# Linear-attention plus top-2 mixture-of-experts block with layer norms and residuals

A Trainium2 kernel in raw Bass, and a series of changes to it. Each change is traced through the code, then its result is given.

The kernel normalises 128-token tiles, forms queries, keys and values by split-precision matmuls, and routes each token to two experts. Pool gathers the routed rows into `gathered`. PE transposes them and runs up and down products per step, and the scalar and vector engines apply GELU, multiply and evacuate. Pool scatters the results to `y_rows`, while expert 0 runs over all tokens. Attention work is cut into pieces placed in `pieces_at` among the expert steps, using `bank_x`, `bank_a` and a `state` built from `bank_y`. Every cross-engine order is an explicit semaphore count, and `acc` collects all sums before it is stored.

## The inputs

The reference program's inputs, by name, type and shape:

~~~text
L0_attn_x: float32 [2, 1024, 128]
L0_attn_gamma: float32 [128]
L0_attn_beta: float32 [128]
L0_attn_Wqkv: float32 [128, 384]
L0_attn_Wout: float32 [128, 128]
L0_ffn_Wg: float32 [8, 128]
L0_ffn_W1: float32 [8, 128, 512]
L0_ffn_W2: float32 [8, 256, 128]
~~~

## The kernel

This version passes the check below. Parts that the changes do not touch are left out, as marked.

~~~python
from contextlib import ExitStack
import concourse.bass as bass
from concourse import mybir
F32 = mybir.dt.float32
F32R = mybir.dt.float32r
F16 = mybir.dt.float16
BF16 = mybir.dt.bfloat16
I32 = mybir.dt.int32
ALU = mybir.AluOpType
ACT = mybir.ActivationFunctionType
AX = mybir.AxisListType
P = 128
LN_EPS = 1e-5
DENOM_EPS = 1e-6
HEADS = 16
TOP_K = 2
CAPACITY_FACTOR = 1.25
GROUP = 4
DENSE = 1
EARLY = 2
DENSE_AFTER = (7,7)
ATT_FROM = 36
ATT_EVERY = 2
GATHERS_AHEAD = 5
W1_EARLY = 2
LO_EARLY = 2
EARLY_SUMS = 2
KV_LAG = 8
SLOTS_AT = 6
LIST_AT = 2
PRE_POOL = 2
DROPPED = 8192.0
PARTS = ((0, 3), (3, 2))
def moe_attention_block(nc, x, gamma, beta, wqkv, wout, wg_t, w1, w2, out):
    B, L, D = x.shape
    N = B * L
    E, _, F2 = w1.shape
    F = F2 // 2
    T = N // P
    G = T // GROUP
    TB = L // P
    CAP = int(N * TOP_K * CAPACITY_FACTOR / E)
    ST = CAP // P
    R = E - DENSE
    RT = R * ST
    HD = D // HEADS
    FC = F // P
    QKV = 3 * D
    KVW = D + HEADS
    assert D == P and CAP % P == 0 and sum(n for _, n in PARTS) == ST and N <= 2048 and FC == 2
    routed_steps = [(e, j0, nj) for e in range(DENSE, E) for j0, nj in PARTS]
    all_token_steps = [(e, g * GROUP, GROUP, None) for e in range(DENSE) for g in range(G)]
    steps = []
    for r, (e, j0, nj) in enumerate(routed_steps):
        steps.append((e, j0, nj, r))
# ... lines 56 to 59 left out
    S = len(steps)
    step_of_routed = [s for s in range(S) if steps[s][3] is not None]
    dense_steps = [s for s in range(S) if steps[s][3] is None]
    U = T // 2
    KT = TOP_K * T
    pieces = [[("queries", g)] for g in range(G)]
    for u in range(U + 2):
        pieces.append(([("transposes", u - 1)] if 0 <= u - 1 < U else [])
# ... lines 68 to 73 left out
    for i, piece in enumerate(pieces):
        i = ATT_FROM + i * ATT_EVERY
        pieces_at.setdefault(spots[i] if i < len(spots) else "end", []).extend(piece)
    sum_tiles, sums_with = [], {}
    def note_sum(name, tiles):
        sum_tiles.append(tiles)
        sums_with[name] = len(sum_tiles)
    for s, c in chunks:
        assert not pieces_at.get((s, c, 0)) or s >= EARLY_SUMS + EARLY
        if c == 0 and EARLY_SUMS <= s < EARLY_SUMS + EARLY:
            for j in range(GROUP):
                note_sum(("early", s - EARLY_SUMS), (all_token_steps[s - EARLY_SUMS][1] + j,))
        for kind, u in pieces_at.get((s, c, 0), []) + pieces_at.get((s, c, 1), []):
            if kind == "projection":
                note_sum((kind, u), (2 * u, 2 * u + 1))
        if s >= 1 and c == FC - 1 and steps[s - 1][3] is None:
            for j in range(GROUP):
                note_sum(("step", s - 1), (steps[s - 1][1] + j,))
    for kind, u in pieces_at.get("end", []):
        if kind == "projection":
            note_sum((kind, u), (2 * u, 2 * u + 1))
    assert steps[-1][1] == T - GROUP and steps[-1][3] is None
    for t in range(0, T, 2):
# ... lines 97 to 99 left out
        for k in range(TOP_K):
            note_sum(("fetched", t, k), (t,))
    def earlier_sum(index, tiles):
        return max([i + 1 for i in range(index) if set(sum_tiles[i]) & set(tiles)], default=0)
    x_tiles = x.rearrange("b (t p) d -> p (b t) d", p=P)
    out_tiles = out.rearrange("b (t p) d -> p (b t) d", p=P)
    xn_rows = nc.dram_tensor("xn_rows", [N, D], F32).ap()
    y_rows = nc.dram_tensor("y_rows", [TOP_K * N + R * CAP, D], F32).ap()
    xn_rows_tiles = xn_rows.rearrange("(t p) d -> p t d", p=P)
    y_rows_tiles = y_rows[0:TOP_K * N, :].rearrange("(t p) d -> p t d", p=P)
    with ExitStack() as ctx:
        def sb(name, shape, dt=F32):
            return ctx.enter_context(nc.sbuf_tensor(name, shape, dt))
        def sem(name):
            return ctx.enter_context(nc.semaphore(name))
# ... lines 115 to 207 left out
        bank_x = [ctx.enter_context(nc.psum_tensor(f"bank_x{i}", [P, 512], F32)) for i in range(2)]
        bank_h = [ctx.enter_context(nc.psum_tensor(f"bank_h{i}", [P, 512], F32)) for i in range(4)]
        bank_y = ctx.enter_context(nc.psum_tensor("bank_y", [P, 512], F32))
        bank_a = ctx.enter_context(nc.psum_tensor("bank_a", [P, 512], F32))
# ... lines 212 to 248 left out
        list_ready = sem("list_ready")
        target_ready = sem("target_ready")
        zeros_ready = sem("zeros_ready")
        gates_ready = sem("gates_ready")
# ... lines 253 to 260 left out
        pre_late_ready = sem("pre_late_ready")
        val_ready = sem("val_ready")
        exp_ready = sem("exp_ready")
        qk_ready = sem("qk_ready")
        kv_added = sem("kv_added")
        qT_raw = sem("qT_raw")
        qT_ready = sem("qT_ready")
        state_ready = sem("state_ready")
        att_raw = sem("att_raw")
        att_ready = sem("att_ready")
# ... lines 271 to 287 left out
        pool_added = sem("pool_added")
        weighted_ready = sem("weighted_ready")
        block = ctx.enter_context(nc.Block())
        @block.sync
        def _(sp):
            for g in range(G):
                sp.dma_start(xs[:, g * GROUP:(g + 1) * GROUP, :],
                             x_tiles[:, g * GROUP:(g + 1) * GROUP, :]).then_inc(x_in[g], 16)
            for i in range(E // 2):
                sp.dma_start(w1_raw[:, 2 * i:2 * i + 2, :],
                             w1[2 * i:2 * i + 2].rearrange("e p n -> p e n")).then_inc(w1_in[i], 16)
                if i == 0:
                    sp.dma_start(w2_sb[:, 0:2, :, :],
                                 w2[0:2].rearrange("e (c p) d -> p e c d", p=P)).then_inc(w2_in[0], 16)
            sp.dma_start(w2_sb[:, 2:E, :, :],
                         w2[2:E].rearrange("e (c p) d -> p e c d", p=P)).then_inc(w2_in[1], 16)
            sp.wait_ge(zeros_ready, 1)
            for k in range(TOP_K):
                sp.dma_start(y_rows_tiles[:, k * T:(k + 1) * T, :],
                             zeros[:, :].unsqueeze(1).broadcast_to((P, T, D))).then_inc(zeros_stored, 16)
            for g in range(G):
                sp.wait_ge(xn_ready, g + 1)
                sp.wait_ge(xn_act_ready, g + 1)
                sp.dma_start(xn_rows_tiles[:, g * GROUP:(g + 1) * GROUP, :],
                             xn[:, g * GROUP:(g + 1) * GROUP, :]).then_inc(xn_stored, 16)
            sp.wait_ge(y_stored, 16 * RT)
            for g in range(G):
                for k in range(TOP_K):
                    sp.dma_start(fetched[:, k, g * GROUP:(g + 1) * GROUP, :],
                                 y_rows_tiles[:, k * T + g * GROUP:k * T + (g + 1) * GROUP, :]
                                 ).then_inc(fetched_in[g], 16)
            for g in range(G):
                sp.wait_ge(acc_added, earlier_sum(len(sum_tiles), range(g * GROUP, (g + 1) * GROUP)))
                sp.wait_ge(pool_added, (g + 1) * TOP_K)
                sp.dma_start(out_tiles[:, g * GROUP:(g + 1) * GROUP, :],
                             acc[:, g * GROUP:(g + 1) * GROUP, :]).then_inc(out_stored, 16)
            sp.wait_ge(out_stored, 16 * G)
        @block.gpsimd
        def _(pool):
            count = [0]
            def link(ins):
                count[0] += 1
                ins.then_inc(pool_step, 1)
                pool.wait_ge(pool_step, count[0])
            link(nc.gpsimd.memset(ident[:], 0.0))
            nc.gpsimd.affine_select(out=ident[:], in_=ident[:], compare_op=ALU.not_equal, fill=1.0,
                                    base=0, pattern=[[-1, P]], channel_multiplier=1).then_inc(ident_ready, 1)
            link(nc.gpsimd.memset(earlier[:], 1.0))
            nc.gpsimd.affine_select(out=earlier[:], in_=earlier[:], compare_op=ALU.is_gt, fill=0.0,
                                    base=0, pattern=[[1, P]], channel_multiplier=-1)
            nc.gpsimd.memset(ones_bf[:], 1.0)
            link(nc.gpsimd.memset(head_cols[:], 1.0))
            link(nc.gpsimd.affine_select(out=head_cols[:], in_=head_cols[:], compare_op=ALU.is_ge, fill=0.0,
                                         base=0, pattern=[[-HD, HEADS]], channel_multiplier=1))
            link(nc.gpsimd.affine_select(out=head_cols[:], in_=head_cols[:], compare_op=ALU.is_ge, fill=0.0,
                                         base=HD - 1, pattern=[[HD, HEADS]], channel_multiplier=-1))
            nc.gpsimd.tensor_copy(head_block[:, :].rearrange("p (h c) -> p h c", h=HEADS),
                                  head_cols[:, :].unsqueeze(2).broadcast_to((P, HEADS, HD)))
            nc.gpsimd.iota(token_id[:], pattern=[[0, TOP_K], [P, T]], base=0, channel_multiplier=1,
                           allow_small_or_imprecise_dtypes=True)
            nc.gpsimd.memset(zeros[:], 0.0).then_inc(zeros_ready, 1)
            nc.gpsimd.iota(no_token[:], pattern=[[P, RT]], base=(TOP_K + 1) * N, channel_multiplier=1,
                           allow_small_or_imprecise_dtypes=True)
            nc.gpsimd.iota(rank[:], pattern=[[0, T], [-1, E]], base=E, channel_multiplier=0,
                           allow_small_or_imprecise_dtypes=True)
            link(nc.gpsimd.memset(first_slot[:], DROPPED))
            nc.gpsimd.iota(iota_tiles[:], pattern=[[1, RT], [0, KT]], base=0, channel_multiplier=0,
                           allow_small_or_imprecise_dtypes=True)
            nc.gpsimd.iota(iota_rows[:, :, :], pattern=[[1, P], [0, KT]], base=0, channel_multiplier=0,
# ... lines 357 to 359 left out
            def lower_w1(e):
                pool.wait_ge(w1_hi_ready, e + 1)
                nc.gpsimd.tensor_tensor(w1_lo[:, e, :], w1_raw[:, e, :], w1_hi[:, e, :].bitcast(F32),
                                        ALU.subtract).then_inc(w1_lo_ready, 1)
# ... lines 364 to 371 left out
            for t in range(PRE_POOL):
                pool.wait_ge(scaled_ready, t + 1)
                nc.gpsimd.tensor_tensor(pre[:, t, :], pre[:, t, :], bias[:, 0:2 * D],
                                        ALU.add).then_inc(pre_ready, 1)
            pool.wait_ge(xn_stored, 16 * G)
            pool.wait_ge(list_ready, 1)
            def gather(r):
                for n in range(r * ST, (r + 1) * ST):
                    nc.gpsimd.indirect_dma_start(
                        gathered[:, n, :], None, xn_rows,
                        bass.IndirectOffsetOnAxis(ap=slot_token[:, n:n + 1], axis=0),
                    ).then_inc(rows_in[r], 16)
            def scatter(r):
                if r == 0:
                    pool.wait_ge(zeros_stored, 16 * TOP_K)
                    pool.wait_ge(target_ready, 1)
                for i, (j0, nj) in enumerate(PARTS):
                    pool.wait_ge(y_evac, len(PARTS) * r + i + 1)
                    for n in range(r * ST + j0, r * ST + j0 + nj):
                        nc.gpsimd.indirect_dma_start(
                            y_rows, bass.IndirectOffsetOnAxis(ap=slot_target[:, n:n + 1], axis=0),
                            gathered[:, n, :], None,
                        ).then_inc(y_stored, 16)
            for r in range(R):
                gather(r)
# ... lines 397 to 410 left out
        def _(act):
# ... lines 412 to 416 left out
            def root(g):
                act.wait_ge(mv_ready, g + 1)
                nc.scalar.activation(std1[:, g * GROUP:(g + 1) * GROUP], mv[:, g * GROUP:(g + 1) * GROUP, 1],
                                     ACT.Sqrt, bias=eps[:, 0:1]).then_inc(std1_ready, 1)
            def normalise(g):
                act.wait_ge(nmi_ready, g + 1)
                for t in range(g * GROUP + 2, (g + 1) * GROUP):
                    ins = nc.scalar.activation(xn[:, t, :], xs[:, t, :], ACT.Identity, scale=inv1[:, t:t + 1],
                                               bias=nmi[:, t:t + 1])
                ins.then_inc(xn_act_ready, 1)
            def transposed(g):
                act.wait_ge(xT_raw, g + 1)
                nc.scalar.activation(xT[:, g * 512:(g + 1) * 512], bank_x[g % 2][:, :],
                                     ACT.Copy).then_inc(xT_ready, 1)
            def upper_transposed(g):
                act.wait_ge(xT_ready, g + 1)
                nc.scalar.activation(xT_hi[:, g * 512:(g + 1) * 512], xT[:, g * 512:(g + 1) * 512],
                                     ACT.Copy).then_inc(xT_hi_ready, 1)
            def upper_w1(i):
                act.wait_ge(w1_in[i], 16)
                for e in (2 * i, 2 * i + 1):
                    nc.scalar.activation(w1_hi[:, e, :], w1_raw[:, e, :], ACT.Copy).then_inc(w1_hi_ready, 1)
# ... lines 439 to 457 left out
            act.wait_ge(bias_raw, 1)
            nc.scalar.activation(bias[:, :], bank_a[:, 0:QKV], ACT.Copy).then_inc(bias_ready, 1)
            for i in range(EARLY):
                for c in range(FC):
# ... lines 462 to 467 left out
            def scaled_values(t):
                nc.scalar.activation(val[:, t, 0:D], bank_h[t % 4][:, 2 * D:QKV], ACT.Copy,
                                     scale=inv2[:, t:t + 1]).then_inc(val_ready, 1)
            for t in range(PRE_POOL):
                if t < EARLY:
                    act.wait_ge(early_down, t + 1)
                    nc.scalar.activation(y_early[:, t, :], bank_x[t][:, :], ACT.Copy).then_inc(early_y, 1)
                act.wait_ge(qkv_raw, t + 1)
                nc.scalar.activation(pre[:, t, :], bank_h[t % 4][:, 0:2 * D], ACT.Copy,
                                     scale=inv2[:, t:t + 1]).then_inc(scaled_ready, 1)
                scaled_values(t)
            for u in range(U):
                if 2 * u < PRE_POOL:
                    act.wait_ge(pre_ready, 2 * u + 2)
                else:
                    act.wait_ge(pre_late_ready, 2 * u + 2 - PRE_POOL)
                nc.scalar.activation(expo[:, 2 * u:2 * u + 2, :], pre[:, 2 * u:2 * u + 2, :], ACT.Exp)
                nc.scalar.activation(pre[:, 2 * u:2 * u + 2, :], pre[:, 2 * u:2 * u + 2, :],
                                     ACT.Relu).then_inc(exp_ready, 1)
                if 2 * u >= PRE_POOL:
                    scaled_values(2 * u)
                    scaled_values(2 * u + 1)
                if u == 1:
                    act.wait_ge(gap_ready, 1)
                    nc.scalar.activation(gap_exp[:, :], gap[:, :], ACT.Exp).then_inc(gap_exp_ready, 1)
            def attention_piece(kind, u):
                if kind == "queries":
                    act.wait_ge(qT_raw, u + 1)
                    nc.scalar.activation(qT[:, u * 512:(u + 1) * 512], bank_x[0][:, :],
                                         ACT.Copy).then_inc(qT_ready, 1)
                elif kind == "transposes":
                    act.wait_ge(attT_raw, u + 1)
                    if u >= 2:
                        act.wait_ge(proj_raw, u - 1)
                    nc.scalar.activation(attT[u % 2][:, :], bank_x[1][:, 0:2 * P],
                                         ACT.Copy).then_inc(attT_ready, 1)
            def split_gathered(s):
                r = steps[s][3]
                cols = steps[s][2] * P
                act.wait_ge(xg_raw, r + 1)
                if r >= 2:
                    act.wait_ge(up_done, FC * (step_of_routed[r - 2] + 1))
                nc.scalar.activation(xg_hi[r % 2][:, 0:cols], bank_x[0][:, 0:cols],
                                     ACT.Copy).then_inc(xg_hi_ready, 1)
            def evacuate(s):
                r = steps[s][3]
                if r is None:
                    return
                nj = steps[s][2]
                act.wait_ge(down_done, s + 1)
                n = (steps[s][0] - DENSE) * ST + steps[s][1]
                nc.scalar.activation(gathered[:, n:n + nj, :],
                                     bank_y[:, 0:nj * P].rearrange("p (j d) -> p j d", d=D),
                                     ACT.Copy).then_inc(y_evac, 1)
            act.wait_ge(early_hid, FC * EARLY)
            if steps[0][3] is not None:
                split_gathered(0)
            nc.scalar.activation(unused_gelu[:, :], eps[:, :], ACT.Gelu)
            for s in range(S):
                cols = steps[s][2] * P
                for c in range(FC):
                    i = FC * s + c
                    for piece in pieces_at.get((s, c, 0), []):
                        attention_piece(*piece)
                    act.wait_ge(up_done, i + 1)
                    if i >= 2:
                        act.wait_ge(hid_ready, i - 1)
                    nc.scalar.activation(gelu[i % 2][:, 0:cols], bank_h[2 * c][:, 0:cols],
                                         ACT.Gelu).then_inc(gelu_ready, 1)
                    if c == 0 and s + 1 < S and steps[s + 1][3] is not None:
                        split_gathered(s + 1)
                    for piece in pieces_at.get((s, c, 1), []):
                        attention_piece(*piece)
                    if c == 0 and s == hurried:
                        evacuate(s - 1)
                if s >= 1 and s != hurried:
                    evacuate(s - 1)
            evacuate(S - 1)
            for piece in pieces_at.get("end", []):
                attention_piece(*piece)
            act.wait_ge(gates_ready, TOP_K)
            for g in range(G):
                act.wait_ge(fetched_in[g], 16 * TOP_K)
                for k in range(TOP_K):
                    for t in range(g * GROUP + 1, (g + 1) * GROUP, 2):
                        ins = nc.scalar.activation(fetched[:, k, t, :], fetched[:, k, t, :], ACT.Copy,
                                                   scale=gate_routed[k][:, t:t + 1])
                    ins.then_inc(weighted_ready, 1)
        @block.vector
        def _(dve):
            count = [0]
            def link(ins):
                count[0] += 1
                ins.then_inc(dve_step, 1)
                dve.wait_ge(dve_step, count[0])
            nc.vector.memset(eps[:], LN_EPS).then_inc(eps_ready, 1)
            nc.vector.memset(val[:, :, D:D + 2], 1.0)
            def statistics(g):
                dve.wait_ge(x_in[g], 16)
                for t in range(g * GROUP, (g + 1) * GROUP):
                    ins = nc.vector.bn_stats(stats[:, t, :], xs[:, t, :])
                link(ins)
                for t in range(g * GROUP, (g + 1) * GROUP):
                    ins = nc.vector.bn_aggr(mv[:, t, :], stats[:, t, :])
                ins.then_inc(mv_ready, 1)
            def normalise(g):
                t0, t1 = g * GROUP, (g + 1) * GROUP
                dve.wait_ge(std1_ready, g + 1)
                link(nc.vector.reciprocal(inv1[:, t0:t1], std1[:, t0:t1]))
                nc.vector.scalar_tensor_tensor(nmi[:, t0:t1], mv[:, t0:t1, 0], -1.0, inv1[:, t0:t1],
                                               ALU.mult, ALU.mult).then_inc(nmi_ready, 1)
                for t in range(t0, t0 + 2):
                    ins = nc.vector.tensor_scalar(xn[:, t, :], xs[:, t, :], mv[:, t, 0:1], inv1[:, t:t + 1],
                                                  ALU.subtract, ALU.mult)
                ins.then_inc(xn_ready, 1)
# ... lines 583 to 594 left out
            def first_sum(g):
                dve.wait_ge(xn_ready, g + 1)
                dve.wait_ge(xn_act_ready, g + 1)
                nc.vector.tensor_tensor(acc[:, g * GROUP:(g + 1) * GROUP, :], xs[:, g * GROUP:(g + 1) * GROUP, :],
                                        xn[:, g * GROUP:(g + 1) * GROUP, :], ALU.add).then_inc(acc_ready, 1)
# ... lines 600 to 613 left out
            def over_experts(ap):
                return ap.unsqueeze(2).broadcast_to((P, T, E))
# ... lines 616 to 631 left out
            def early_hidden(i):
                for c in range(FC):
                    dve.wait_ge(early_gelu, FC * i + c + 1)
                    nc.vector.tensor_tensor(hid[i % 2][:, c, :], gelu[c][:, :], bank_h[2 * c + 1][:, :],
                                            ALU.mult).then_inc(early_hid, 1)
# ... lines 637 to 664 left out
            def queries_keys(u):
                dve.wait_ge(exp_ready, u + 1)
                nc.vector.scalar_tensor_tensor(pre[:, 2 * u:2 * u + 2, :], expo[:, 2 * u:2 * u + 2, :], 1.0,
                                               pre[:, 2 * u:2 * u + 2, :], ALU.min, ALU.add).then_inc(qk_ready, 1)
            dve.wait_ge(bias_ready, 1)
            for t in range(PRE_POOL, T):
                if t == PRE_POOL + LIST_AT:
                    dve.wait_ge(slots_ready, 1)
                    nc.vector.tensor_copy(slot_token[:, :], bank_a[:, 384:384 + RT]).then_inc(list_ready, 1)
                dve.wait_ge(qkv_raw, t + 1)
                nc.vector.scalar_tensor_tensor(pre[:, t, :], bank_h[t % 4][:, 0:2 * D], inv2[:, t:t + 1],
# ... lines 676 to 681 left out
            def lower_w1(e):
                dve.wait_ge(w1_in[e // 2], 16)
                link(nc.vector.tensor_copy(w1_hi[:, e, :], w1_raw[:, e, :]))
                nc.vector.tensor_tensor(w1_lo[:, e, :], w1_raw[:, e, :], w1_hi[:, e, :].bitcast(F32),
                                        ALU.subtract).then_inc(w1_late_ready, 1)
            def before_sum(tiles):
                if sums[0] == 0:
                    dve.wait_ge(acc_ready, G)
                elif earlier_sum(sums[0], tiles):
                    dve.wait_ge(acc_added, earlier_sum(sums[0], tiles))
                sums[0] += 1
            def add_fetched(t, k):
                if t % GROUP == 0 and k == 0:
                    dve.wait_ge(fetched_in[t // GROUP], 16 * TOP_K)
                before_sum((t,))
                nc.vector.scalar_tensor_tensor(acc[:, t, :], fetched[:, k, t, :], gate_routed[k][:, t:t + 1],
                                               acc[:, t, :], ALU.mult, ALU.add).then_inc(acc_added, 1)
            def attention_piece(kind, u):
                if kind == "numerators":
                    dve.wait_ge(att_raw, u + 1)
                    both = bank_a[:, 0:2 * KVW].rearrange("p (t c) -> p t c", t=2)
                    link(nc.vector.tensor_scalar(den[:, :, :], both[:, :, D:KVW], DENOM_EPS, None, ALU.add))
                    link(nc.vector.reciprocal(den_inv[:, :, :], den[:, :, :]))
                    if u >= 2:
                        dve.wait_ge(attT_raw, u - 1)
                    for i in range(2):
                        ins = nc.vector.tensor_tensor(
                            att[u % 2][:, i, :].rearrange("p (h c) -> p h c", h=HEADS),
                            both[:, i, 0:D].rearrange("p (h c) -> p h c", h=HEADS),
                            den_inv[:, i, :].unsqueeze(2).broadcast_to((P, HEADS, HD)), ALU.mult)
                    ins.then_inc(att_ready, 1)
                elif kind == "projection":
                    dve.wait_ge(proj_raw, u + 1)
                    before_sum((2 * u, 2 * u + 1))
                    nc.vector.tensor_tensor(acc[:, 2 * u:2 * u + 2, :], acc[:, 2 * u:2 * u + 2, :],
                                            bank_x[0][:, 0:2 * D].rearrange("p (t d) -> p t d", t=2),
                                            ALU.add).then_inc(acc_added, 1)
            def add_early(i):
                e, t0, nt, _ = all_token_steps[i]
                dve.wait_ge(early_y, i + 1)
                for j in range(nt):
                    before_sum((t0 + j,))
                    nc.vector.scalar_tensor_tensor(
                        acc[:, t0 + j, :], y_early[:, i, j * D:(j + 1) * D], gate_dense[:, t0 + j, e:e + 1],
                        acc[:, t0 + j, :], ALU.mult, ALU.add).then_inc(acc_added, 1)
            def targets_and_gates():
                dve.wait_ge(slots_ready, 2)
                held, second = bank_a[:, 384 + RT:384 + 2 * RT], bank_a[:, 384 + 2 * RT:384 + 3 * RT]
                nc.vector.scalar_tensor_tensor(vacant[:, :], held, 0.0, no_token[:, :], ALU.is_equal, ALU.mult)
                nc.vector.tensor_copy(choices[:, :], held)
                link(nc.vector.tensor_copy(target[:, :], bank_a[:, 384:384 + RT]))
                link(nc.vector.tensor_tensor(choices[:, :], choices[:, :], second, ALU.add))
                link(nc.vector.scalar_tensor_tensor(target[:, :], choices[:, :], float(N), target[:, :], ALU.mult, ALU.add))
                nc.vector.scalar_tensor_tensor(slot_target[:, :], target[:, :], -float(N), vacant[:, :],
                                               ALU.add, ALU.add).then_inc(target_ready, 1)
                dve.wait_ge(gap_exp_ready, 1)
                link(nc.vector.tensor_scalar(gate_sum[:, :], gap_exp[:, :], 1.0, None, ALU.add))
# ... lines 739 to 741 left out
                    nc.vector.tensor_tensor(gate_routed[k][:, :], gate[k][:, :], kept_routed[:, k, :],
                                            ALU.mult).then_inc(gates_ready, 1)
                link(nc.vector.tensor_tensor(gate_dense[:, :, :], chosen[:, 0, :, :], over_experts(gate[0][:, :]), ALU.mult))
                link(nc.vector.tensor_tensor(gate_part[:, :, :], chosen[:, 1, :, :], over_experts(gate[1][:, :]), ALU.mult))
                link(nc.vector.tensor_tensor(gate_dense[:, :, :], gate_dense[:, :, :], gate_part[:, :, :], ALU.add))
                link(nc.vector.tensor_tensor(gate_dense[:, :, :], gate_dense[:, :, :], kept[:, :, :], ALU.mult))
            def split_gathered(s):
                r = steps[s][3]
                cols = steps[s][2] * P
                dve.wait_ge(xg_hi_ready, r + 1)
                nc.vector.tensor_tensor(xg_lo[r % 2][:, 0:cols], bank_x[0][:, 0:cols],
                                        xg_hi[r % 2][:, 0:cols].bitcast(F32),
                                        ALU.subtract).then_inc(xg_lo_ready, 1)
            def add_dense(s):
                e, t0, nt, r = steps[s]
                if r is not None:
                    return
                dve.wait_ge(down_done, s + 1)
                for j in range(nt):
                    before_sum((t0 + j,))
                    nc.vector.scalar_tensor_tensor(
                        acc[:, t0 + j, :], bank_y[:, j * D:(j + 1) * D], gate_dense[:, t0 + j, e:e + 1],
                        acc[:, t0 + j, :], ALU.mult, ALU.add).then_inc(acc_added, 1)
            if steps[0][3] is not None:
                split_gathered(0)
            for e in range(W1_EARLY, DENSE + 2):
                lower_w1(e)
            dve.wait_ge(kv_added, B)
            for b in range(B):
                kv = bank_y[:, b * (D + 2):(b + 1) * (D + 2)]
                link(nc.vector.tensor_scalar(v_bias[b], bias[:, 2 * D:QKV], kv[:, D:D + 1], None, ALU.mult))
                link(nc.vector.tensor_tensor(v_bias[b], v_bias[b], kv[:, 0:D], ALU.add))
                nc.vector.tensor_tensor(state[b][:, 0:D], v_bias[b], head_block[:, :], ALU.mult)
                nc.vector.tensor_scalar(state[b][:, D:KVW], head_cols[:, :], kv[:, D:D + 1], None,
                                        ALU.mult).then_inc(state_ready, 1)
            dve.wait_ge(early_down, EARLY)
            for s in range(S):
                cols = steps[s][2] * P
                for c in range(FC):
                    i = FC * s + c
                    for piece in pieces_at.get((s, c, 0), []):
                        attention_piece(*piece)
                    dve.wait_ge(gelu_ready, i + 1)
                    if c == 0 and s >= 2:
                        dve.wait_ge(down_done, s - 1)
                    nc.vector.tensor_tensor(hid[s % 2][:, c, 0:cols], gelu[i % 2][:, 0:cols],
                                            bank_h[2 * c + 1][:, 0:cols], ALU.mult).then_inc(hid_ready, 1)
                    if c == 0 and s + 1 < S and steps[s + 1][3] is not None:
                        split_gathered(s + 1)
                    if (s, c) == (0, 1):
                        targets_and_gates()
                    if c == 0 and EARLY_SUMS <= s < EARLY_SUMS + EARLY:
                        add_early(s - EARLY_SUMS)
                    for piece in pieces_at.get((s, c, 1), []):
                        attention_piece(*piece)
                if s + 1 < S and steps[s + 1][3] is not None:
                    if steps[s + 1][1] == 0 and DENSE + 2 <= steps[s + 1][0] + 1 < E:
# ... lines 799 to 803 left out
            for t in range(0, T, 2):
                if t == T - GROUP:
                    add_dense(S - 1)
                for k in range(TOP_K):
                    add_fetched(t, k)
        @block.tensor
        def _(pe):
            def product(dst, halves, last=None):
                (a_hi, a_lo), (b_hi, b_lo) = halves
                nc.tensor.matmul(dst, a_lo, b_hi, start=True, stop=False)
                nc.tensor.matmul(dst, a_hi, b_lo, start=False, stop=False)
                return nc.tensor.matmul(dst, a_hi, b_hi, start=False, stop=True)
            def x_halves(t):
                return xT_hi[:, t * P:(t + 1) * P], xT_lo[:, t * P:(t + 1) * P]
            def transpose_group(g):
                pe.wait_ge(xn_ready, g + 1)
                pe.wait_ge(xn_act_ready, g + 1)
                if g >= 2:
                    pe.wait_ge(xT_ready, g - 1)
                for j in range(GROUP):
                    ins = nc.tensor.transpose(bank_x[g % 2][:, j * P:(j + 1) * P], xn[:, g * GROUP + j, :],
                                              ident[:, :])
                ins.then_inc(xT_raw, 1)
            def logits_group(g):
                pe.wait_ge(xT_ready, g + 1)
                for t in range(g * GROUP, (g + 1) * GROUP):
                    ins = nc.tensor.matmul(bank_y[:, t * E:(t + 1) * E], xT[:, t * P:(t + 1) * P], wg_sb[:, :],
                                           start=True, stop=True)
                if g == G - 1:
                    ins.then_inc(logits_ready, 1)
# ... lines 834 to 842 left out
            logits_group(3)
            nc.tensor.matmul(bank_a[:, 0:QKV], beta_cols, wqkv_sb[:, :],
                             start=True, stop=True).then_inc(bias_raw, 1)
            def qkv_tile(t):
                g = t // GROUP
                if g < LO_EARLY:
                    pe.wait_ge(xT_lo_ready, g + 1)
                else:
                    pe.wait_ge(xT_late_ready, g - LO_EARLY + 1)
                if t >= 4:
                    pe.wait_ge(val_ready, t - 3)
                product(bank_h[t % 4][:, 0:QKV], (x_halves(t), (wqkv_hi[:, :], wqkv_lo[:, :]))).then_inc(qkv_raw, 1)
            def early_products(i):
# ... lines 856 to 871 left out
            def early_results(i):
                e = all_token_steps[i][0]
                pe.wait_ge(early_hid, FC * (i + 1))
                pe.wait_ge(w2_in[min(e // 2, 1)], 16)
                for j in range(GROUP):
                    for c in range(FC):
                        ins = nc.tensor.matmul(bank_x[i][:, j * D:(j + 1) * D], hid[i][:, c, j * P:(j + 1) * P],
                                               w2_sb[:, e, c, :], start=(c == 0), stop=(c == FC - 1))
                ins.then_inc(early_down, 1)
# ... lines 881 to 883 left out
            before = bank_y[:, 128:128 + T * E]
            nc.tensor.matmul(before, earlier[:, :], assigned[:, :, :], start=True, stop=False)
            for t in range(T - 1):
                ins = nc.tensor.matmul(before[:, (t + 1) * E:].rearrange("p (t e) -> p t e", e=E), ones_bf[:, :],
                                       assigned[:, t:t + 1, :].broadcast_to((P, T - 1 - t, E)),
                                       start=False, stop=(t == T - 2))
# ... lines 890 to 901 left out
            pe.wait_ge(hot_ready, 1)
            for n in range(KT):
                ins = nc.tensor.matmul(bank_a[:, 384:384 + 2 * RT], hot_row[:, :, n], hot[:, :, n],
                                       start=(n == 0), stop=(n == KT - 1))
            ins.then_inc(slots_ready, 1)
            def kv_tile(t):
                b = t // TB
                if t == 0:
                    pe.wait_ge(list_ready, 1)
                pe.wait_ge(qk_ready, t // 2 + 1)
                pe.wait_ge(val_ready, t + 1)
                ins = nc.tensor.matmul(bank_y[:, b * (D + 2):(b + 1) * (D + 2)], pre[:, t, D:2 * D], val[:, t, :],
                                       start=(t % TB == 0), stop=(t % TB == TB - 1))
                if t % TB == TB - 1:
                    ins.then_inc(kv_added, 1)
            for t in range(SLOTS_AT, T):
                qkv_tile(t)
                if t >= SLOTS_AT + 2 and t >= KV_LAG:
                    for v in range(0 if t == max(SLOTS_AT + 2, KV_LAG) else t - KV_LAG, t - KV_LAG + 1):
                        kv_tile(v)
            pe.wait_ge(list_ready, 1)
            for n in range(T, KT):
                ins = nc.tensor.matmul(bank_a[:, 384 + 2 * RT:384 + 3 * RT], hot_row[:, :, n], hot_tile[:, :, n],
                                       start=(n == T), stop=(n == KT - 1))
            ins.then_inc(slots_ready, 1)
            bank_x0_read = [(early_y, EARLY)]
            def attention_piece(kind, u):
                if kind == "queries":
                    pe.wait_ge(*bank_x0_read[0])
                    bank_x0_read[0] = (qT_ready, u + 1)
                    for j in range(GROUP):
                        ins = nc.tensor.transpose(bank_x[0][:, j * P:(j + 1) * P], pre[:, u * GROUP + j, 0:D],
                                                  ident[:, :])
                    ins.then_inc(qT_raw, 1)
                elif kind == "numerators":
                    if u == 0:
                        pe.wait_ge(target_ready, 1)
                    pe.wait_ge(qT_ready, u // 2 + 1)
                    if u >= 1:
                        pe.wait_ge(att_ready, u)
                    for i in range(2):
                        t = 2 * u + i
                        ins = nc.tensor.matmul(bank_a[:, i * KVW:(i + 1) * KVW], qT[:, t * P:(t + 1) * P],
                                               state[t // TB][:, :], start=True, stop=True)
                    ins.then_inc(att_raw, 1)
                elif kind == "transposes":
                    pe.wait_ge(att_ready, u + 1)
                    if u >= 1:
                        pe.wait_ge(attT_ready, u)
                    else:
                        pe.wait_ge(early_y, EARLY)
                    for i in range(2):
                        ins = nc.tensor.transpose(bank_x[1][:, i * P:(i + 1) * P], att[u % 2][:, i, :], ident[:, :])
                    ins.then_inc(attT_raw, 1)
                else:
                    pe.wait_ge(attT_ready, u + 1)
                    pe.wait_ge(*bank_x0_read[0])
                    bank_x0_read[0] = (acc_added, sums_with["projection", u])
                    for i in range(2):
                        ins = nc.tensor.matmul(bank_x[0][:, i * D:(i + 1) * D], attT[u % 2][:, i * P:(i + 1) * P],
                                               wout_sb[:, :], start=True, stop=True)
                    ins.then_inc(proj_raw, 1)
            def transpose_slots(s):
                e, j0, nj, r = steps[s]
                if j0 == 0:
                    pe.wait_ge(rows_in[e - DENSE], 16 * ST)
                pe.wait_ge(*bank_x0_read[0])
                bank_x0_read[0] = (xg_lo_ready, r + 1)
                for j in range(nj):
                    n = (e - DENSE) * ST + j0 + j
                    ins = nc.tensor.transpose(bank_x[0][:, j * P:(j + 1) * P], gathered[:, n, :], ident[:, :])
                ins.then_inc(xg_raw, 1)
            def up(s):
# ... lines 975 to 1000 left out
            def down(s):
# ... lines 1002 to 1008 left out
                else:
                    pe.wait_ge(state_ready, B)
                pe.wait_ge(w2_in[min(e // 2, 1)], 16)
                for j in range(nj):
                    for c in range(FC):
                        ins = nc.tensor.matmul(bank_y[:, j * D:(j + 1) * D], hid[s % 2][:, c, j * P:(j + 1) * P],
                                               w2_sb[:, e, c, :], start=(c == 0), stop=(c == FC - 1))
                ins.then_inc(down_done, 1)
            transpose_slots(0)
            for t in range(T - KV_LAG, T):
                kv_tile(t)
            pe.wait_ge(val_ready, T)
            for s in range(S):
                up(s)
# ... lines 1023 to 1027 left out
def kernel(L0_attn_x, L0_attn_gamma, L0_attn_beta, L0_attn_Wqkv, L0_attn_Wout, L0_ffn_Wg, L0_ffn_W1, L0_ffn_W2):
# ... lines 1029 to 1043 left out
    for name, a in laid_out.items():
        a = np.ascontiguousarray(a)
        arrays[f"in_{name}"] = a
        args.append(nc.dram_tensor(f"in_{name}", a.shape, mybir.dt.from_np(a.dtype), kind="ExternalInput").ap())
    shape = np.asarray(L0_attn_x).shape
    args.append(nc.dram_tensor("out_block", shape, F32, kind="ExternalOutput").ap())
# ... lines 1050 to 1053 left out
~~~

## The check

Each version is built for the chip and then run in the instruction-level simulator with its race detector on. The run must end, and the outputs must be finite and agree with the reference within bounds. A version can fail by a data race (a PSUM bank conflict among them), a semaphore race, a deadlock, NaN or inf, wrong values, a read of memory that it has not written, or a refusal by the build. The simulator fills memory that was never written with NaN and refuses most reads of bytes that still belong to an earlier tile.

## Change 1, to the kernel above

~~~diff
--- before.py
+++ after.py
@@ -21,7 +21,7 @@
 DENSE_AFTER = (7,7)
 ATT_FROM = 36
 ATT_EVERY = 2
-GATHERS_AHEAD = 5
+GATHERS_AHEAD = 4
 W1_EARLY = 2
 LO_EARLY = 2
 EARLY_SUMS = 2
@@ -926,7 +926,17 @@
             ins.then_inc(slots_ready, 1)
             bank_x0_read = [(early_y, EARLY)]
             def attention_piece(kind, u):
-                if kind == "queries":
+                if kind == "state":
+                    b = u
+                    pe.wait_ge(qk_ready, U)
+                    pe.wait_ge(val_ready, T)
+                    if b >= 1:
+                        pe.wait_ge(state_ready, b)
+                    for t in range(b * TB, (b + 1) * TB):
+                        ins = nc.tensor.matmul(bank_a[:, b * (D + 2):(b + 1) * (D + 2)], pre[:, t, D:2 * D],
+                                               val[:, t, :], start=(t == b * TB), stop=(t == (b + 1) * TB - 1))
+                    ins.then_inc(kv_added, 1)
+                elif kind == "queries":
                     pe.wait_ge(*bank_x0_read[0])
                     bank_x0_read[0] = (qT_ready, u + 1)
                     for j in range(GROUP):
@@ -935,7 +945,7 @@
                     ins.then_inc(qT_raw, 1)
                 elif kind == "numerators":
                     if u == 0:
-                        pe.wait_ge(target_ready, 1)
+                        pe.wait_ge(state_ready, B)
                     pe.wait_ge(qT_ready, u // 2 + 1)
                     if u >= 1:
                         pe.wait_ge(att_ready, u)
~~~

GATHERS_AHEAD falls to 4, the tensor engine's attention_piece gains a "state" branch that accumulates into bank_a, and the first "numerators" piece waits for state_ready instead of target_ready. Two things are to be checked: whether targets_and_gates has finished reading bank_a before "numerators" first writes it, and whether every kind placed in pieces_at is handled alike by all three attention_piece functions.

In `targets_and_gates` the vector engine reads `bank_a` at `(s, c) == (0, 1)`, while `state_ready` is raised before its step loop, so `pe.wait_ge(state_ready, B)` does not cover those reads. The next line does: `pe.wait_ge(qT_ready, u // 2 + 1)` needs the scalar engine's first queries copy. A step has four spots, so `ATT_FROM = 36` puts that copy in step 9, after a wait for `hid_ready` at i - 1 = 16. The third `hid_ready` already comes from step 1, behind `targets_and_gates` on a strict FIFO queue (the Trainium skill, PSUM). The write is ordered.

The diff appends nothing to `pieces`. In the kernel above PE's `else` would run a "state" tuple as a projection and miscount `proj_raw`, so none exists. The new branch never runs, and `kv_added` keeps its B increments.

Four experts gathered ahead suffice: DVE waits `down_done` at s - 1 before `split_gathered(s + 1)` frees `bank_x[0]`, so a `down` follows transposes at most three routed steps later, two experts on.

Verdict: it passes the check.

Result: the version passed the check.

## Change 2, to the kernel above

This one passes the check and is taken as given; a later change starts from it.

~~~diff
--- before.py
+++ after.py
@@ -19,13 +19,13 @@
 DENSE = 1
 EARLY = 2
 DENSE_AFTER = (7,7)
-ATT_FROM = 36
+ATT_FROM = 32
 ATT_EVERY = 2
-GATHERS_AHEAD = 5
+GATHERS_AHEAD = 4
 W1_EARLY = 2
 LO_EARLY = 2
 EARLY_SUMS = 2
-KV_LAG = 8
+KV_LAG = 6
 SLOTS_AT = 6
 LIST_AT = 2
 PRE_POOL = 2
@@ -312,10 +312,8 @@
                              xn[:, g * GROUP:(g + 1) * GROUP, :]).then_inc(xn_stored, 16)
             sp.wait_ge(y_stored, 16 * RT)
             for g in range(G):
-                for k in range(TOP_K):
-                    sp.dma_start(fetched[:, k, g * GROUP:(g + 1) * GROUP, :],
-                                 y_rows_tiles[:, k * T + g * GROUP:k * T + (g + 1) * GROUP, :]
-                                 ).then_inc(fetched_in[g], 16)
+                sp.dma_start(fetched[:, 0, g * GROUP:(g + 1) * GROUP, :],
+                             y_rows_tiles[:, g * GROUP:(g + 1) * GROUP, :]).then_inc(fetched_in[g], 16)
             for g in range(G):
                 sp.wait_ge(acc_added, earlier_sum(len(sum_tiles), range(g * GROUP, (g + 1) * GROUP)))
                 sp.wait_ge(pool_added, (g + 1) * TOP_K)
@@ -545,6 +543,10 @@
             evacuate(S - 1)
             for piece in pieces_at.get("end", []):
                 attention_piece(*piece)
+            act.wait_ge(y_stored, 16 * RT)
+            for g in range(G):
+                act.dma_start(fetched[:, 1, g * GROUP:(g + 1) * GROUP, :],
+                              y_rows_tiles[:, T + g * GROUP:T + (g + 1) * GROUP, :]).then_inc(fetched_in[g], 16)
             act.wait_ge(gates_ready, TOP_K)
             for g in range(G):
                 act.wait_ge(fetched_in[g], 16 * TOP_K)
~~~

## Change 3, on top of change 2

~~~diff
--- before.py
+++ after.py
@@ -768,8 +768,8 @@
                 split_gathered(0)
             for e in range(W1_EARLY, DENSE + 2):
                 lower_w1(e)
-            dve.wait_ge(kv_added, B)
             for b in range(B):
+                dve.wait_ge(kv_added, b + 1)
                 kv = bank_y[:, b * (D + 2):(b + 1) * (D + 2)]
                 link(nc.vector.tensor_scalar(v_bias[b], bias[:, 2 * D:QKV], kv[:, D:D + 1], None, ALU.mult))
                 link(nc.vector.tensor_tensor(v_bias[b], v_bias[b], kv[:, 0:D], ALU.add))
~~~

The vector engine's wait on kv_added moves inside the loop over b, asking for b + 1 each time instead of B once beforehand. Two things are to be checked: whether reads of bank_y for one batch are ordered against kv_tile's matmuls for the next batch in that bank, and whether kv_added at b + 1 means that batch b's sums are complete.

With `KV_LAG = 6` in the version it starts from, PE runs `kv_tile` 0 to 9 inside the `qkv_tile` loop, then `transpose_slots(0)`, then tiles 10 to 15. `logits_group(3)` and `N <= 2048` give T = 16, B divides T, and four batches of 130 columns would overflow `bank_y`; with B = 2 and `TB` = 8, tile 7 raises `kv_added` to 1, and tiles 8 to 15 write `bank_y[:, 130:260]`. Tiles 8 and 9 precede the transposes that `split_gathered(0)` depends on. Tiles 10 to 15 wait only for `qk_ready` and `val_ready`, never for DVE's batch-0 reads.

DVE now passes `dve.wait_ge(kv_added, b + 1)` at 1 and starts `tensor_scalar(v_bias[b], ..., kv[:, D:D + 1]`, a read of column 128. Nothing places tiles 10 to 15 before or after that read. `bank_y` is 512 fp32 wide, one 2 KiB bank, and both engines use all 128 partitions.

A count of b + 1 does mean complete sums: the increment sits on batch b's last matmul, and matmuls complete in program order. Disjoint columns do not help, since the Trainium skill's PSUM page forbids two engines in one bank and quadrant at once. The read can collide on the chip too.

Verdict: it fails with a data race.

Result: the version failed with a data race.

~~~text
PsumBankConflict: PSUM bank conflict (core 0): DVE READ(bank_y) and the earlier PE WRITE(bank_y) both use PSUM bank 6, partitions 0-31, and nothing orders them: the earlier instruction is PE instruction #204 and engine DVE is only synchronized with PE instructions through #198. Two engines may not access one 2048-byte PSUM bank within the same 32-partition quadrant at the same time, reads included and whether or not their bytes overlap (here partitions 0-127 on PE and 0-127 on DVE): the bank is one single-ported RAM per partition and the hardware does not arbitrate. On trn2 the NEFF runs to completion and NRT reports TRAINIUM_NC_ERROR_TYPE_PSUM_COLLISION (NRT_EXEC_COMPLETED_WITH_ERR, code 1004), a colliding read can return corrupted data and a colliding Activation or DVE write is mostly dropped; measured for every pairing of a PE write, an Activation read or write and a DVE read or write in one block, clean across quadrants and across banks. Order the two with a semaphore wait, or put them on different banks. (neuron-cc's scheduler fences such pairs, in a pass concourse does not run; Tile serializes the accesses to each PSUM bank.)
[cut]
~~~

## Change 4, to the kernel above

This one passes the check and is taken as given; later changes start from it.

~~~diff
--- before.py
+++ after.py
@@ -21,7 +21,7 @@
 DENSE_AFTER = (7,7)
 ATT_FROM = 36
 ATT_EVERY = 2
-GATHERS_AHEAD = 5
+GATHERS_AHEAD = 4
 W1_EARLY = 2
 LO_EARLY = 2
 EARLY_SUMS = 2
~~~

## Change 5, on top of change 4

~~~diff
--- before.py
+++ after.py
@@ -545,6 +545,10 @@
             evacuate(S - 1)
             for piece in pieces_at.get("end", []):
                 attention_piece(*piece)
+            act.wait_ge(y_stored, 16 * RT)
+            for g in range(G):
+                act.dma_start(fetched[:, 1, g * GROUP:(g + 1) * GROUP, :],
+                              y_rows_tiles[:, T + g * GROUP:T + (g + 1) * GROUP, :]).then_inc(fetched_in[g], 16)
             act.wait_ge(gates_ready, TOP_K)
             for g in range(G):
                 act.wait_ge(fetched_in[g], 16 * TOP_K)
~~~

After its last pieces the scalar queue now waits for y_stored and issues, per group, a DMA into fetched[:, 1] that increments fetched_in; the sync queue's loads are unchanged. Two things are to be checked: whether the scalar queue's wait for y_stored can be met from that place, and whether fetched_in at 16 * TOP_K means that every DMA writing that group of fetched has landed.

`evacuate(S - 1)` and every earlier evacuation stand before `act.wait_ge(y_stored, 16 * RT)`, so all 14 `y_evac` increments that `scatter` awaits are already issued by the scalar engine. The sync queue waits for the same `16 * RT` before its loads, and the scalar engine already needed those loads a few lines later. The new wait can be met.

For each group the sync queue still issues k = 0 and k = 1, worth 32 on `fetched_in[g]`, and the scalar queue adds a third DMA worth 16. The sync queue's k = 1 load and the new one both write `fetched[:, 1, g * GROUP:(g + 1) * GROUP, :]`. Each waits for `y_stored`; neither waits for the other. The Trainium skill's DMA page says only a waited completion semaphore orders two DMAs, so already in group 0 two writes of the same bytes race.

Those two writes carry identical rows. The second fault is worse on a chip, and comes later: `16 * TOP_K` is 32 of 48, so a late copy can overwrite rows already scaled in place.

Verdict: it fails with a data race.

Result: the version failed with a data race.

~~~text
RaceCondition: Single-core race (core 0)
WRITE(expo) without proper synchronization with prior op WRITE(expo) that updates fetched_in0 to 32, but this WRITE only waited on fetched_in0 >= 0. Both are SDMA packets (numbered per (queue, engine) ring, over the whole run, in the order their producers registered them): prior is packets on HWDGE queue of SP (qSPDynamicHW) engines 0,1,2,3,4,5,6,7,8,9,10,11,12,13,14,15 (#17 on engine 0); current is packets on HWDGE queue of Activation (qActDynamicHW) engines 0,1,2,3,4,5,6,7,8,9,10,11,12,13,14,15 (#5 on engine 0): different DMA queues, and nothing but a waited semaphore orders packets across q [cut]
[cut]
~~~
